# A change to a kernel

A Trainium2 kernel in raw Bass. Each change is traced through the code before it is run; then its result is given, and at the end why.

## The inputs

From the reference program:

~~~python
kernel_name = 'mk_gnn_preln_d2_gnn_r8_5d7da8'
~~~

The reference program's inputs, by name, type and shape:

~~~text
x: float32 [6250, 512]
src: int32 [100000]
dst: int32 [100000]
edge_attr_4: float32 [100000, 4]
edge_attr_8: float32 [100000, 8]
L0_gnn_W0: float32 [512, 512]
L0_gnn_b0: float32 [512]
L0_gnn_lw0: float32 [512, 512]
L0_gnn_lb0: float32 [512]
L0_gnn_g0: float32 [512]
L0_gnn_be0: float32 [512]
L0_gnn_W1: float32 [512, 512]
L0_gnn_b1: float32 [512]
L0_gnn_lw1: float32 [512, 512]
L0_gnn_lb1: float32 [512]
L0_gnn_g1: float32 [512]
L0_gnn_be1: float32 [512]
L0_gnn_pw: float32 [512, 512]
L0_gnn_pb: float32 [512]
L1_gnn_W_up0: float32 [128, 128]
L1_gnn_W_up1: float32 [128, 128]
L1_gnn_W_mlp1: float32 [8, 64]
L1_gnn_W_mlp2: float32 [64, 64]
L1_gnn_W_mlp3: float32 [64, 64]
L1_gnn_W_mlp4: float32 [64, 512]
L1_gnn_W_out0: float32 [256, 128]
L1_gnn_W_out1: float32 [256, 128]
~~~

## The kernel

This version passes the check below. Parts that the changes do not touch are left out, as marked.

~~~python
from contextlib import ExitStack
import concourse.bass as bass
from concourse import mybir
P = 128
N, D, E = 6250, 512, 100000
NW = (N + P - 1) // P
NPAD = NW * P
TAIL = N - (NW - 1) * P
NT = 784
NG = NT // 2
NB = 8
NF = 4
NU = 4
KC = D // P
HID = 64
RB = 8
EPS = 1e-5
SILU_2MOM = 1.679177
AVG = 10.0
ALU = mybir.AluOpType
ACT = mybir.ActivationFunctionType
F32 = mybir.dt.float32
BF16 = mybir.dt.bfloat16
F16 = mybir.dt.float16
I32 = mybir.dt.int32
X = mybir.AxisListType.X
def build(nc, a, out):
    with ExitStack() as ctx:
        def sb(name, shape, dt=F32):
            return ctx.enter_context(nc.sbuf_tensor(name, shape, dt))
        def sem(name):
            return ctx.enter_context(nc.semaphore(name))
        def dram(name, shape, dt=F32):
            return nc.dram_tensor(name, shape, dt).ap()
        hid_d = dram("hid_d", (NG, P, P))
        tab_d = [dram("tab0_d", (NPAD, 2 * D), F16), dram("tab1_d", (NPAD, 2 * D), F16)]
        r0_d = dram("r0_d", (NPAD, D))
        x1_d = dram("x1_d", (NPAD, D))
        up_d = dram("up_d", (NPAD, D))
        ext_d = dram("ext_d", (2, NG))
        rng_d = dram("rng_d", (NW, 2), I32)
        bank = [ctx.enter_context(nc.psum_tensor(f"bank{i}", [P, D], F32)) for i in range(8)]
        src_i = sb("src_i", [P, NT], I32)
        dst_f = sb("dst_f", [P, NT])
        y_t = sb("y_t", [P, NT * 4])
        ident = sb("ident", [P, P])
        iota = sb("iota", [P, P])
        iota_w = sb("iota_w", [P, P])
        zeros = sb("zeros", [P, D], BF16)
        eps = sb("eps", [P, 1])
        rdeg = sb("rdeg", [P, NW])
        dinv = sb("dinv", [P, NW])
        dinv2 = sb("dinv2", [P, NW])
        rng = sb("rng", [1, 2 * NW], I32)
        dup = sb("dup", [P, 2, NW])
        dse = sb("dse", [P, 2, NW])
        rse = sb("rse", [P, 2, NW])
        bound = sb("bound", [P, 2, 8])
        dense_w = sb("dense_w", [P, 5, KC, D])
        W = {k: dense_w[:, i, :, :] for i, k in enumerate(("W0", "lw0", "W1", "lw1", "pw"))}
# ... lines 61 to 68 left out
        ring_h = ring[:, :].bitcast(F16).rearrange("p (b k n) -> p b k n", b=NB, k=2)
        ring_u = ring[:, 0:NU * 2 * D].rearrange("p (b k n) -> p b k n", b=NU, k=2)
        early = [ring[:, i * NT:(i + 1) * NT] for i in range(5)]
        dst_i, hi_i, lo_i = (t.bitcast(I32) for t in early[0:3])
        hi_f, lo_f = early[3:5]
        dst_g = ring[0:NG // 4, 5 * NT:5 * NT + 1024].bitcast(I32)
# ... lines 75 to 95 left out
        tn = sb("tn", [P, 2, D])
        t32 = sb("t32", [P, 2, D])
        tout = sb("tout", [P, 2, 2 * D], F16)
# ... lines 99 to 104 left out
        idx = sb("idx", [P, NB, 2], I32)
# ... lines 106 to 109 left out
        AT = sb("AT", [P, 8, P])
# ... lines 111 to 127 left out
        def s(name):
            return sem(name)
# ... lines 130 to 132 left out
        s_cst, s_wz, s_wsc, s_rcol = s("constants_ready"), s("weights_zeroed"), s("weights_scaled"), s("ranges_ready")
# ... lines 134 to 139 left out
        x_in = [s(f"x_in{i}") for i in range(2)]
# ... lines 141 to 144 left out
        n_g, n_t32, n_hi = s("norm_times_g"), s("norm_table_f32"), s("norm_table_high")
        def peeled(eng, stages):
            depth = max(d for d, _ in stages)
            for w in range(depth + 1):
                for d, f in stages:
                    if w - d >= 0:
                        f(w - d)
            with eng.Fori(depth + 1, NW) as w:
                for d, f in stages:
                    f(w - d)
            for w in range(NW, NW + depth):
                for d, f in stages:
                    if w - d < NW:
                        f(w - d)
        def after(eng, sm, w, per=1):
            if isinstance(w, int):
                if w > 0:
                    eng.wait_ge(sm, w * per)
            else:
                eng.wait_ge(sm, w * per)
        def looped(eng, body, n):
            body(0)
            with eng.Fori(1, n) as i:
                body(i)
        def rows(t, w):
            return t[w * P:(w + 1) * P, :] if isinstance(w, int) else t[bass.ds(w * P, P), :]
        def col(t, w):
            return t[:, w:w + 1] if isinstance(w, int) else t[:, bass.ds(w, 1)]
        def window_range(eng, w):
            at = w * 2
            if isinstance(w, int):
                la, ha = rng[0:1, at:at + 1], rng[0:1, at + 1:at + 2]
            else:
                la, ha = rng[0:1, bass.ds(at, 1)], rng[0:1, bass.ds(w * 2 + 1, 1)]
            return eng.value_load(la, min_val=0, max_val=NG - 2), eng.value_load(ha, min_val=2, max_val=NG)
        def pick(eng, sel, lo, hi, body):
            if hi - lo == 1:
                body(lo)
                return
            mid = (lo + hi) // 2
            with eng.If(sel < mid):
                pick(eng, sel, lo, mid, body)
            with eng.Else():
                pick(eng, sel, mid, hi, body)
        def over_windows(eng, window):
            window(0)
            window(1)
            with eng.Fori(2, NW - 1) as w:
                window(w)
            window(NW - 1)
        block = ctx.enter_context(nc.Block())
        def gcn_sems(L):
            names = ("used", "onehot", "arrived", "sum_done", "agg_ready", "self_in", "self_high", "self_done",
                     "turned", "at_a", "at_b", "dense_done", "y_read", "relu_done", "r_stored", "tab_stored",
                     "stats", "std", "scale", "tn", "t32", "high", "tout", "r0_in", "xs_ready", "xs_turned", "xT_ready",
                     "proj_done", "x_in", "x1_ready", "x1_stored", "h_ready", "h_turned", "hT_ready", "up_done",
                     "up_ready", "up_stored")
            S = {k: s(f"gcn{L}_{k}") for k in names}
            S["got"] = [s(f"gcn{L}_gathered{k}") for k in range(NF)]
            return S
        G = [gcn_sems(0), gcn_sems(1)]
        w_bank = [[bank[2], bank[3]], [bank[7], bank[5]]]
        m_bank = [bank[4], bank[6]]
        M = {k: s("tp_" + k) for k in (
            "idx_ready", "w_done", "w13", "t2", "q0", "p2", "u_used", "w_read", "onehot", "seg_done",
            "sum_done", "mA", "mB", "turned", "mT_a", "mT_b", "o_done", "x1_in", "out_ready", "stored")}
        M["got"] = [s(f"tp_gathered{k}") for k in range(NU)]
        M["hid_in"] = [s(f"tp_hidden_in{k}") for k in range(2)]
        @block.sync
        def _(sp):
            for t, k in ((src_i[:, :], "src_t"), (dst_i, "dst_t"), (dst_g, "dst_g"), (y_t[:, :], "ea_t")):
                sp.dma_start(t, a[k]).then_inc(s_edge, 16)
            for k in bia:
                sp.dma_start(bia[k][:, :], a[k].rearrange("(a d) -> a d", a=1).broadcast_to([P, D])).then_inc(s_small, 16)
            sp.dma_start(wup[:, 0, :], a["W_up0"]).then_inc(s_small, 16)
            sp.dma_start(wup[:, 1, :], a["W_up1"]).then_inc(s_small, 16)
            sp.dma_start(wo[:, 0:2, :], a["W_out0"].rearrange("(c p) n -> p c n", p=P)).then_inc(s_small, 16)
            sp.dma_start(wo[:, 2:4, :], a["W_out1"].rearrange("(c p) n -> p c n", p=P)).then_inc(s_small, 16)
            sp.wait_ge(s_wz, 3)
            for t, k, n in ((w1, "W_mlp1", RB), (w2, "W_mlp2", HID), (w3, "W_mlp3", HID)):
                for h in range(2):
                    sp.dma_start(t[h * n:(h + 1) * n, h * HID:(h + 1) * HID], a[k]).then_inc(s_small, 16)
            for h in range(2):
                for c, f in enumerate((0, 2, 1, 3)):
                    sp.dma_start(w4[h * HID:(h + 1) * HID, c * P:(c + 1) * P],
                                 a["W_mlp4"][:, f * P:(f + 1) * P]).then_inc(s_small, 16)
# ... lines 231 to 240 left out
            def load_x(j):
                for b in range(2):
                    if not isinstance(j, int) or j > 0:
                        sp.wait_ge(n_h, j * 2 - 1 + b)
                    sp.dma_start(xin[:, b, :], a["x"][bass.ds((j * 2 + b) * P, P), :]).then_inc(x_in[b], 16)
            def store_table(j):
                for b in range(2):
                    sp.wait_ge(n_out, j * 2 + 1 + b)
                    sp.dma_start(tab_d[0][bass.ds((j * 2 + b) * P, P), :], tout[:, b, :]).then_inc(t_st[b], 16)
            load_x(0)
            with sp.Fori(0, NW // 2 - 1) as j:
                load_x(j + 1)
                store_table(j)
            sp.wait_ge(n_h, NW - 2)
            sp.dma_start(xin[0:TAIL, 0, :], a["x"][N - TAIL:N, :]).then_inc(x_in[0], 16)
            store_table(NW // 2 - 1)
            sp.wait_ge(n_out, NW)
            sp.dma_start(tab_d[0][(NW - 1) * P:, :], tout[:, 0, :]).then_inc(t_st[0], 16)
            sp.wait_ge(t_st[0], 16 * (NW // 2 + 1))
            sp.wait_ge(t_st[1], 16 * (NW // 2))
            for L in range(2):
                S = G[L]
                def self_rows(w, S=S, L=L):
                    after(sp, S["self_done"], w)
                    sp.dma_start(tw[:, :], rows(tab_d[L], w)).then_inc(S["self_in"], 16)
                def store_r(w, S=S):
                    sp.wait_ge(S["relu_done"], w + 1)
                    sp.dma_start(rows(r0_d, w), r[:, :]).then_inc(S["r_stored"], 16)
                def store_tab(w, S=S):
                    sp.wait_ge(S["tout"], w + 1)
                    sp.dma_start(rows(tab_d[1], w), tout[:, 0, :]).then_inc(S["tab_stored"], 16)
                def load_r0(w, S=S):
                    after(sp, S["xs_ready"], w)
                    sp.dma_start(r0w[:, :], rows(r0_d, w)).then_inc(S["r0_in"], 16)
                def load_x(w, S=S):
                    after(sp, S["x1_ready"], w)
                    if isinstance(w, int) and w == NW - 1:
                        sp.dma_start(xw[0:TAIL, :], a["x"][N - TAIL:N, :]).then_inc(S["x_in"], 16)
                    else:
                        sp.dma_start(xw[:, :], rows(a["x"], w)).then_inc(S["x_in"], 16)
                def store_x1(w, S=S):
                    sp.wait_ge(S["x1_ready"], w + 1)
                    sp.dma_start(rows(x1_d, w), x1[:, :]).then_inc(S["x1_stored"], 16)
                def store_up(w, S=S):
                    sp.wait_ge(S["up_ready"], w + 1)
                    sp.dma_start(rows(up_d, w), uo[:, :]).then_inc(S["up_stored"], 16)
                c = sp.alloc_register(f"sp_gcn{L}_count")
                sp.reg_mov(c, 1)
                def relay(w, S=S, c=c):
                    lo, hi = window_range(sp, w)
                    with sp.Fori(lo, hi) as g:
                        n = sp.snap(c)
                        def arrived(b):
                            sp.wait_ge(S["got"][b], sp.snap((n + (NF - 1)) // NF * 32))
                            sp.nop().then_inc(S["arrived"], 1)
                            sp.reg_add(c, c, 1)
                        pick(sp, sp.snap(n % NF), 0, NF, arrived)
                def load_ef(j):
                    for b in range(2):
                        if not isinstance(j, int) or j > 0:
                            sp.wait_ge(m1, j * 2 - 1 + b)
                        sp.dma_start(ef[:, b, :], a["ef_t"][:, bass.ds((j * 2 + b) * D, D)]).then_inc(ef_in[b], 16)
                def store_hid(j):
                    for b in range(2):
                        sp.wait_ge(a3, j * 2 + 1 + b)
                        sp.dma_start(hid_d[bass.ds((j * 2 + b) * 4, 4), :, :].rearrange("g p e -> p g e"),
                                     hC[:, b, :].rearrange("p (g e) -> p g e", g=4)).then_inc(hid_out[b], 16)
                if L == 0:
                    peeled(sp, [(0, relay), (0, load_ef), (0, self_rows), (4, store_hid), (3, store_r), (3, store_tab)])
                    sp.wait_ge(S["r_stored"], 16 * NW)
                    sp.wait_ge(S["tab_stored"], 16 * NW)
                else:
                    peeled(sp, [(0, relay), (0, self_rows), (2, load_r0), (5, store_x1), (4, load_x), (7, store_up)])
                    sp.wait_ge(S["x1_stored"], 16 * NW)
                    sp.wait_ge(S["up_stored"], 16 * NW)
            sp.wait_ge(hid_out[0], 16 * (NG // 8))
            sp.wait_ge(hid_out[1], 16 * (NG // 8))
            c = sp.alloc_register("sp_tp_count")
            sp.reg_mov(c, 1)
            def hidden(w):
                lo, hi = window_range(sp, w)
                with sp.Fori(lo, hi) as g:
                    n = sp.snap(c)
                    def load(b):
                        sp.wait_ge(M["w_done"], n)
                        sp.reg_add(c, c, 1)
                        sp.dma_start(hid[:, b, :], hid_d[bass.ds(g, 1), :, :].rearrange("g p e -> p (g e)")).then_inc(
                            M["hid_in"][b], 16)
                    pick(sp, sp.snap(n % 2), 0, 2, load)
            def load_x1(w):
                after(sp, M["out_ready"], w)
                sp.dma_start(xw[:, :], rows(x1_d, w)).then_inc(M["x1_in"], 16)
            def store_out(w):
                sp.wait_ge(M["out_ready"], w + 1)
                if isinstance(w, int) and w == NW - 1:
                    sp.dma_start(out[N - TAIL:N, :], x1[0:TAIL, :]).then_inc(M["stored"], 16)
                else:
                    sp.dma_start(rows(out, w), x1[:, :]).then_inc(M["stored"], 16)
            peeled(sp, [(0, hidden), (2, store_out), (1, load_x1)])
            sp.wait_ge(M["stored"], 16 * NW)
        @block.gpsimd
        def _(g_):
            g_.iota(iota_i[:, :], [[1, P]], base=0, channel_multiplier=0).then_inc(s_cst, 1)
            g_.iota(pid_i[:, :], [[1, 1]], base=0, channel_multiplier=1).then_inc(s_cst, 1)
            g_.iota(asc_i[:, :], [[1, NG]], base=1, channel_multiplier=0).then_inc(s_cst, 1)
            g_.iota(wlo_i[:, :], [[1, 1]], base=0, channel_multiplier=P).then_inc(s_cst, 1)
            g_.memset(eps[:, :], EPS).then_inc(s_cst, 1)
            g_.memset(zeros[:, :], 0.0).then_inc(s_cst, 1)
            g_.memset(w1[:, :], 0.0).then_inc(s_wz, 1)
            g_.memset(w2[:, :], 0.0).then_inc(s_wz, 1)
            g_.memset(w3[:, :], 0.0).then_inc(s_wz, 1)
            def norm_tiles(j, bs):
                for b in bs:
                    g_.wait_ge(n_t, j * 2 + 1 + b)
                    g_.tensor_tensor(tn[:, b, :], tn[:, b, :], bia["g0"][:, :], ALU.mult).then_inc(n_g, 1)
                for b in bs:
                    g_.wait_ge(n_hi, j * 2 + 1 + b)
                    g_.tensor_tensor(tout[:, b, D:], t32[:, b, :], tout[:, b, 0:D], ALU.subtract).then_inc(n_out, 1)
            looped(g_, lambda j: norm_tiles(j, (0, 1)), NW // 2)
            norm_tiles(NW // 2, (0,))
            def gathers(S, table, name, buffers, ring_v, idx_t, idx_by_pool):
                c = g_.alloc_register(f"pool_{name}_count")
                g_.reg_mov(c, 1)
                d = g_.alloc_register(f"pool_{name}_issued")
                g_.reg_mov(d, 0)
                def body(w):
                    lo, hi = window_range(g_, w)
                    with g_.Fori(lo, hi) as g:
                        n = g_.snap(c)
                        if idx_by_pool:
                            g_.wait_ge(S["u_used"], n)
                        else:
                            g_.wait_ge(S["onehot"], n)
                            g_.reg_add(c, c, 1)
                            g_.wait_ge(S["arrived"], n)
                            g_.reg_add(d, d, 1)
                        def gather(b):
                            if idx_by_pool:
                                g_.tensor_copy(idx_t[:, b, :], src_i[:, bass.ds(g * 2, 2)]).then_inc(S["idx_ready"], 1)
                                g_.wait_ge(S["idx_ready"], c)
                                g_.reg_add(c, c, 1)
                            for k in range(2):
                                g_.indirect_dma_start(ring_v[:, b, k, :], None, table,
                                                      bass.IndirectOffsetOnAxis(idx_t[:, b, k:k + 1], 0)).then_inc(S["got"][b % len(S["got"])], 16)
                        pick(g_, g_.snap(n % buffers), 0, buffers, gather)
                peeled(g_, [(0, body)])
            g_.wait_ge(s_edge, 64)
            g_.wait_ge(s_rld, 16)
            g_.wait_ge(t_st[0], 16 * (NW // 2 + 1))
            g_.wait_ge(t_st[1], 16 * (NW // 2))
            gathers(G[0], tab_d[0], "gcn0", NB, ring_h, idx, False)
            g_.wait_ge(G[0]["tab_stored"], 16 * NW)
            gathers(G[1], tab_d[1], "gcn1", NB, ring_h, idx, False)
            g_.wait_ge(G[1]["up_stored"], 16 * NW)
            gathers(M, up_d, "tp", NU, ring_u, idx, True)
        @block.scalar
        def _(ac):
            ac.wait_ge(s_small, 16 * (len(bia) + 4 + 6 + 8))
            ac.mul(w1[:, :], w1[:, :], RB ** -0.5)
            for t in (w2, w3):
                ac.mul(t[:, :], t[:, :], SILU_2MOM * HID ** -0.5)
            ac.mul(w4[:, 0:3 * P], w4[:, 0:3 * P], SILU_2MOM * HID ** -0.5)
            ac.mul(w4[:, 3 * P:], w4[:, 3 * P:], SILU_2MOM * HID ** -0.5 * 3 ** -0.5)
            ac.mul(wup[:, :, :], wup[:, :, :], P ** -0.5)
            ac.mul(wo[:, :, :], wo[:, :, :], (2 * P) ** -0.5 / AVG)
            ac.drain()
            ac.nop().then_inc(s_wsc, 1)
            ac.wait_ge(deg_ready, 1)
            ac.activation(rdeg[:, :], rdeg[:, :], ACT.Sqrt).then_inc(deg_sq, 1)
            def norm_tiles(base, j, bs):
                for b in bs:
                    ac.wait_ge(n_st1, base + 1 + b)
                    ac.activation(mv[:, b, 2:3], mv[:, b, 1:2], ACT.Sqrt, bias=eps[:, 0:1]).then_inc(n_sd1, 1)
                for b in bs:
                    ac.wait_ge(n_rs1, base + 1 + b)
                    ac.activation(hrel[:, b, :], xin[:, b, :], ACT.Relu, bias=mv[:, b, 4:5],
                                  scale=mv[:, b, 3:4]).then_inc(n_h, 1)
                for b in bs:
                    ac.wait_ge(n_st2, base + 1 + b)
                    ac.activation(mv[:, b, 2:3], mv[:, b, 1:2], ACT.Sqrt, bias=eps[:, 0:1]).then_inc(n_sd2, 1)
                for b in bs:
                    ac.wait_ge(n_rs2, base + 1 + b)
                    ac.activation(tn[:, b, :], hrel[:, b, :], ACT.Identity, bias=mv[:, b, 4:5],
                                  scale=mv[:, b, 3:4]).then_inc(n_t, 1)
                for b in bs:
                    ac.wait_ge(n_t32, base + 1 + b)
                    after(ac, t_st[b], j, 16)
                    ac.copy(tout[:, b, 0:D], t32[:, b, :]).then_inc(n_hi, 1)
            looped(ac, lambda j: norm_tiles(j * 2, j, (0, 1)), NW // 2)
            norm_tiles(NW - 1, NW // 2, (0,))
            ac.wait_ge(s_rld, 16)
            for L in range(2):
                S = G[L]
                def self_high(w, S=S, L=L):
                    ac.wait_ge(S["self_in"], (w + 1) * 16)
                    after(ac, S["self_done"], w)
                    ac.mul(hw0[:, :], tw[:, 0:D], col(rse[:, L, :], w)).then_inc(S["self_high"], 1)
                def aggregate(w, S=S, L=L):
                    ac.wait_ge(S["sum_done"], w + 1)
                    after(ac, S["turned"], w)
                    ac.mul(agg[:, :], bank[0][:, :], col(dse[:, L, :], w)).then_inc(S["agg_ready"], 1)
                def copy_at(w, S=S):
                    ac.wait_ge(S["turned"], w + 1)
                    after(ac, S["dense_done"], w)
                    ac.copy(AT[:, 0:4, :], bank[1][:, :].rearrange("p (c n) -> p c n", c=4)).then_inc(S["at_a"], 1)
                def relu_r(w, S=S, L=L):
                    ac.wait_ge(S["y_read"], w + 1)
                    if L == 0:
                        after(ac, S["r_stored"], w, 16)
                    else:
                        after(ac, S["xs_ready"], w)
                    ac.activation(r[:, :], yb[:, :], ACT.Relu).then_inc(S["relu_done"], 1)
                def std(w, S=S):
                    ac.wait_ge(S["stats"], w + 1)
                    ac.activation(mv[:, 0, 2:3], mv[:, 0, 1:2], ACT.Sqrt, bias=eps[:, 0:1]).then_inc(S["std"], 1)
                def scaled(w, S=S):
                    ac.wait_ge(S["scale"], w + 1)
                    ac.activation(tn[:, 0, :], r[:, :], ACT.Identity, bias=mv[:, 0, 4:5],
                                  scale=mv[:, 0, 3:4]).then_inc(S["tn"], 1)
                def high(w, S=S):
                    ac.wait_ge(S["t32"], w + 1)
                    after(ac, S["tab_stored"], w, 16)
                    ac.copy(tout[:, 0, 0:D], t32[:, 0, :]).then_inc(S["high"], 1)
                def copy_xT(w, S=S):
                    ac.wait_ge(S["xs_turned"], w + 1)
                    after(ac, S["proj_done"], w)
                    ac.copy(xT[:, :, :], bank[4][:, :].rearrange("p (c n) -> p c n", c=4)).then_inc(S["xT_ready"], 1)
                def relu_h(w, S=S):
                    ac.wait_ge(S["scale"], w + 1)
                    after(ac, S["h_turned"], w)
                    ac.activation(hrel[:, 0, :], x1[:, :], ACT.Relu, bias=mv[:, 0, 4:5],
                                  scale=mv[:, 0, 3:4]).then_inc(S["h_ready"], 1)
                def copy_hT(w, S=S):
                    ac.wait_ge(S["h_turned"], w + 1)
                    after(ac, S["up_done"], w)
                    ac.copy(hT[:, :, :], bank[6][:, :].rearrange("p (c n) -> p c n", c=4)).then_inc(S["hT_ready"], 1)
                def up_out(w, S=S):
                    ac.wait_ge(S["up_done"], w + 1)
                    after(ac, S["up_stored"], w, 16)
                    ac.copy(uo[:, :], bank[7][:, :]).then_inc(S["up_ready"], 1)
                def act1(j):
                    for b in range(2):
                        ac.wait_ge(m1, j * 2 + 1 + b)
                        if not isinstance(j, int) or j > 0:
                            ac.wait_ge(m2, j * 2 - 1 + b)
                        ac.activation(hA[:, b, :], bank[4 + b][:, :], ACT.Silu).then_inc(a1, 1)
                def act2(j):
                    for b in range(2):
                        ac.wait_ge(m2, j * 2 + 1 + b)
                        if not isinstance(j, int) or j > 0:
                            ac.wait_ge(m3, j * 2 - 1 + b)
                        ac.activation(hB[:, b, :], bank[6 + b][:, :], ACT.Silu).then_inc(a2, 1)
                def act3(j):
                    for b in range(2):
                        after(ac, hid_out[b], j, 16)
                        ac.wait_ge(m3, j * 2 + 1 + b)
                        ac.activation(hC[:, b, :], bank[4 + b][:, :], ACT.Silu).then_inc(a3, 1)
# ... lines 498 to 510 left out
            def weigh(g):
                n = ac.snap(c)
                def pair(u):
# ... lines 514 to 516 left out
                    ac.drain()
                    ac.wait_ge(M["got"][u], ac.snap((n + (NU - 1)) // NU * 32))
                    for k in range(2):
                        ins = ac.mul(q0[:, b, k, :], ring_u[:, u, k, P:2 * P], yg[:, b, 4 * k + 1:4 * k + 2])
                    ins.then_inc(M["q0"], 1)
                    ac.wait_ge(M["w_done"], n + 2)
                    ac.wait_ge(M["u_used"], n + (NU - 1))
                    for k in range(2):
                        ins = ac.mul(w13[:, k, :], w_bank[k][0][:, 0:2 * P], yg[:, b, 4 * k:4 * k + 1])
# ... lines 526 to 535 left out
            def first_pair(w):
                lo, hi = window_range(ac, w)
                ac.reg_mov(lo_r, lo)
                ac.reg_mov(hi_r, hi)
                weigh(lo)
            def rest(w):
                with ac.Fori(ac.snap(lo_r) + 1, ac.snap(hi_r)) as g:
                    weigh(g)
            def keep_a(w):
                ac.wait_ge(M["sum_done"], w + 1)
                after(ac, M["turned"], w)
                ac.copy(mA[:, :], bank[0][:, :]).then_inc(M["mA"], 1)
            def copy_mT(w):
                ac.wait_ge(M["turned"], w + 1)
                after(ac, M["o_done"], w)
                ac.copy(mT[:, 0:4, :], bank[4][:, :].rearrange("p (c n) -> p c n", c=4)).then_inc(M["mT_a"], 1)
            def window(w):
                rest(w)
                if not isinstance(w, int) or w < NW - 1:
                    first_pair(w + 1)
                keep_a(w)
                copy_mT(w)
            first_pair(0)
            over_windows(ac, window)
        @block.vector
        def _(ve):
            ve.wait_ge(s_edge, 64)
            ve.tensor_scalar(hi_i[:, :], dst_i[:, :], 7, None, ALU.arith_shift_right)
            ve.tensor_scalar(lo_i[:, :], dst_i[:, :], 127, None, ALU.bitwise_and)
            ve.tensor_copy(dst_f[:, :], dst_i[:, :])
            for h in range(2):
                dg = dst_g[:, :].rearrange("p (q e) -> p q e", q=4)
                ve.tensor_reduce(ext[:, h, :], dg, X, ALU.min if h == 0 else ALU.max)
            ve.drain()
            ve.nop().then_inc(s_gext, 1)
            ve.tensor_copy(hi_f[:, :], hi_i[:, :])
            ve.tensor_copy(lo_f[:, :], lo_i[:, :])
            ve.wait_ge(s_cst, 6)
            ve.tensor_copy(iota[:, :], iota_i[:, :])
            ve.tensor_copy(pid[:, :], pid_i[:, :])
            ve.tensor_copy(asc[:, :], asc_i[:, :])
            ve.tensor_copy(wlo[:, :], wlo_i[:, :])
            ve.drain()
            ve.tensor_scalar(ident[:, :], iota[:, :], pid[:, 0:1], None, ALU.is_equal)
            ve.wait_ge(s_small, 16 * (len(bia) + 4 + 6 + 8))
            ve.tensor_tensor(bia["b0"][:, :], bia["b0"][:, :], bia["lb0"][:, :], ALU.add)
            ve.tensor_tensor(bia["b1"][:, :], bia["b1"][:, :], bia["lb1"][:, :], ALU.add)
            ve.wait_ge(s_extld, 16)
            ve.tensor_scalar(rcol[:, 4:5], wlo[:, :], float(P), None, ALU.add)
            ve.tensor_scalar(rtmp[:, :], asc[:, :], -1.0, float(NG + 1), ALU.mult, ALU.add)
            ve.drain()
            ve.scalar_tensor_tensor(out=rtmp2[:, :], in0=extb[:, 1, :], scalar=wlo[:, 0:1], in1=rtmp[:, :],
                                    op0=ALU.is_ge, op1=ALU.mult)
# ... lines 589 to 628 left out
            ve.wait_ge(deg_sum, 1)
            ve.tensor_scalar(rdeg[:, :], bank[6][:, 0:NW], 1.0, None, ALU.add).then_inc(deg_ready, 1)
            ve.wait_ge(deg_sq, 1)
            ve.reciprocal(dinv[:, :], rdeg[:, :])
# ... lines 633 to 638 left out
            ve.drain()
            ve.nop().then_inc(deg_ready, 1)
            def stats(src, b):
                ve.bn_stats(st[:, b, :], src)
                ve.drain()
                return ve.bn_aggr(mv[:, b, 0:2], st[:, b, :])
            def scale(b, dcol=None):
                ve.reciprocal(mv[:, b, 3:4], mv[:, b, 2:3])
                ve.drain()
                if dcol is not None:
                    ve.tensor_tensor(mv[:, b, 3:4], mv[:, b, 3:4], dcol, ALU.mult)
                    ve.drain()
                return ve.scalar_tensor_tensor(out=mv[:, b, 4:5], in0=mv[:, b, 0:1], scalar=-1.0, in1=mv[:, b, 3:4],
                                               op0=ALU.mult, op1=ALU.mult)
            def affine(b, dst, g, be, dcol):
                ve.tensor_tensor(tn[:, b, :], tn[:, b, :], g[:, :], ALU.mult)
                ve.drain()
                return ve.scalar_tensor_tensor(out=dst, in0=be[:, :], scalar=dcol, in1=tn[:, b, :],
                                               op0=ALU.mult, op1=ALU.add)
            def norm_tiles(base, j, bs):
                for b in bs:
                    ve.wait_ge(x_in[b], (j + 1) * 16)
                    stats(xin[:, b, :], b).then_inc(n_st1, 1)
                for b in bs:
                    ve.wait_ge(n_sd1, base + 1 + b)
                    scale(b).then_inc(n_rs1, 1)
                for b in bs:
                    ve.wait_ge(n_h, base + 1 + b)
                    stats(hrel[:, b, :], b).then_inc(n_st2, 1)
                for b in bs:
                    ve.wait_ge(n_sd2, base + 1 + b)
                    scale(b, col(dup[:, 0, :], base + b)).then_inc(n_rs2, 1)
                for b in bs:
                    ve.wait_ge(n_g, base + 1 + b)
                    if not isinstance(j, int) or j > 0:
                        ve.wait_ge(n_out, base - 1 + b)
                    ve.scalar_tensor_tensor(out=t32[:, b, :], in0=bia["be0"][:, :], scalar=col(dup[:, 0, :], base + b),
                                            in1=tn[:, b, :], op0=ALU.mult, op1=ALU.add).then_inc(n_t32, 1)
            looped(ve, lambda j: norm_tiles(j * 2, j, (0, 1)), NW // 2)
            norm_tiles(NW - 1, NW // 2, (0,))
            ve.wait_ge(s_rld, 16)
            for L in range(2):
                S = G[L]
                c = ve.alloc_register(f"dve_gcn{L}_count")
                ve.reg_mov(c, 1)
                ve.tensor_copy(iota_w[:, :], iota[:, :])
                def onehots(w, S=S, c=c):
                    lo, hi = window_range(ve, w)
                    ve.drain()
                    with ve.Fori(lo, hi) as g:
                        n = ve.snap(c)
                        ve.wait_ge(S["used"], n)
                        ve.tensor_copy(idx[:, bass.ds(n % NB, 1), :].rearrange("p b k -> p (b k)"),
                                       src_i[:, bass.ds(g * 2, 2)])
                        ve.tensor_tensor(ohp[:, bass.ds(n % NB, 1), :, :].rearrange("p b k e -> p (b k) e"),
                                         iota_w[:, :].unsqueeze(1).broadcast_to([P, 2, P]),
                                         dst_f[:, bass.ds(g * 2, 2)].unsqueeze(2).broadcast_to([P, 2, P]),
                                         ALU.is_equal).then_inc(S["onehot"], 1)
                        ve.reg_add(c, c, 1)
                    ve.drain()
                    ve.tensor_scalar(iota_w[:, :], iota_w[:, :], float(P), None, ALU.add)
                def self_rows(w, S=S, L=L):
                    ve.wait_ge(S["self_high"], w + 1)
                    after(ve, S["turned"], w)
                    ve.scalar_tensor_tensor(out=hw[:, :], in0=tw[:, D:], scalar=col(rse[:, L, :], w), in1=hw0[:, :],
                                            op0=ALU.mult, op1=ALU.add)
                    ve.drain()
                    ve.wait_ge(S["agg_ready"], w + 1)
                    ve.scalar_tensor_tensor(out=agg[:, :], in0=hw[:, :], scalar=col(dinv2, w), in1=agg[:, :],
                                            op0=ALU.mult, op1=ALU.add).then_inc(S["self_done"], 1)
                def copy_at(w, S=S):
                    ve.wait_ge(S["turned"], w + 1)
                    after(ve, S["dense_done"], w)
                    ve.tensor_copy(AT[:, 4:8, :], bank[2][:, :].rearrange("p (c n) -> p c n", c=4)).then_inc(S["at_b"], 1)
                def add_bias(w, S=S, L=L):
                    ve.wait_ge(S["dense_done"], w + 1)
                    after(ve, S["relu_done"], w)
                    ve.tensor_tensor(yb[:, :], bank[3][:, :], bia["b0" if L == 0 else "b1"][:, :],
                                     ALU.add).then_inc(S["y_read"], 1)
                def second_norm(w, S=S):
                    ve.wait_ge(S["relu_done"], w + 1)
                    stats(r[:, :], 0).then_inc(S["stats"], 1)
                    ve.wait_ge(S["std"], w + 1)
                    scale(0, col(dup[:, 1, :], w)).then_inc(S["scale"], 1)
                    ve.wait_ge(S["tn"], w + 1)
                    affine(0, t32[:, 0, :], bia["g1"], bia["be1"], col(dup[:, 1, :], w)).then_inc(S["t32"], 1)
                    ve.wait_ge(S["high"], w + 1)
                    ve.tensor_tensor(tout[:, 0, D:], t32[:, 0, :], tout[:, 0, 0:D], ALU.subtract).then_inc(S["tout"], 1)
                def project_in(w, S=S):
                    ve.wait_ge(S["relu_done"], w + 1)
                    ve.wait_ge(S["r0_in"], (w + 1) * 16)
                    after(ve, S["xs_turned"], w)
                    ve.tensor_tensor(xs[:, :], r[:, :], r0w[:, :], ALU.add).then_inc(S["xs_ready"], 1)
                def residual(w, S=S):
                    ve.wait_ge(S["x_in"], (w + 1) * 16)
                    ve.wait_ge(S["proj_done"], w + 1)
                    after(ve, S["x1_stored"], w, 16)
                    after(ve, S["h_ready"], w)
                    ve.tensor_tensor(x1[:, :], bank[5][:, :], bia["pb"][:, :], ALU.add)
                    ve.drain()
                    ve.tensor_tensor(x1[:, :], x1[:, :], xw[:, :], ALU.add).then_inc(S["x1_ready"], 1)
                    ve.drain()
                    stats(x1[:, :], 0).then_inc(S["stats"], 1)
                    ve.wait_ge(S["std"], w + 1)
                    scale(0).then_inc(S["scale"], 1)
                if L == 0:
                    peeled(ve, [(0, onehots), (2, copy_at), (1, self_rows), (3, add_bias), (3, second_norm)])
# ... lines 746 to 790 left out
            def first_pair(w):
                lo, hi = window_range(ve, w)
                ve.reg_mov(lo_r, lo)
                ve.reg_mov(hi_r, hi)
                messages(lo)
            def rest(w):
                with ve.Fori(ve.snap(lo_r) + 1, ve.snap(hi_r)) as g:
                    messages(g)
                ve.drain()
                ve.tensor_scalar(iota_w[:, :], iota_w[:, :], float(P), None, ALU.add)
                ve.drain()
            def keep_b(w):
                ve.wait_ge(M["sum_done"], w + 1)
                after(ve, M["turned"], w)
                ve.tensor_copy(mB[:, :], bank[1][:, :]).then_inc(M["mB"], 1)
            def copy_mT(w):
                ve.wait_ge(M["turned"], w + 1)
                after(ve, M["o_done"], w)
                ve.tensor_copy(mT[:, 4:8, :], m_bank[1][:, :].rearrange("p (c n) -> p c n", c=4)).then_inc(M["mT_b"], 1)
            def finish(w):
                ve.wait_ge(M["x1_in"], (w + 1) * 16)
                ve.wait_ge(M["o_done"], w + 1)
                after(ve, M["stored"], w, 16)
                ve.tensor_tensor(x1[:, 0:P], xw[:, 0:P], bank[6][:, 0:P], ALU.add)
                ve.tensor_tensor(x1[:, P:].rearrange("p (v m) -> p v m", m=3), xw[:, P:].rearrange("p (v m) -> p v m", m=3),
                                 bank[6][:, P:].rearrange("p (m v) -> p v m", m=3), ALU.add).then_inc(M["out_ready"], 1)
            def window(w):
                rest(w)
                if not isinstance(w, int) or w > 0:
                    finish(w - 1)
                if not isinstance(w, int) or w < NW - 1:
                    first_pair(w + 1)
                keep_b(w)
                copy_mT(w)
# ... lines 825 to 829 left out
        def _(pe):
            pe.wait_ge(s_wsc, 1)
            def touch(t, n, start):
                return pe.matmul(t, zeros[:, 0:P], zeros[:, 0:n], start=start, stop=not start, skip_group_check=True)
            def degrees(j, b):
                pe.wait_ge(oh_rdy, j * 2 + 1 + b)
                for t in range(8):
                    ins = pe.matmul(bank[6][:, 0:NW], ohl[:, b, t, :], ohh[:, b, t, :], start=False, stop=False,
                                    skip_group_check=True)
                ins.then_inc(oh_used, 1)
            def histogram(j):
                degrees(j, 0)
                degrees(j, 1)
            touch(bank[6][:, 0:NW], NW, True)
            looped(pe, histogram, NT // 16)
            touch(bank[6][:, 0:NW], NW, False).then_inc(deg_sum, 1)
            pe.wait_ge(s_big, 16 * len(W))
            pe.wait_ge(deg_ready, 1)
            pe.wait_ge(s_rld, 16)
            for L in range(2):
                S = G[L]
                WC, WL = (W["W0"], W["lw0"]) if L == 0 else (W["W1"], W["lw1"])
                c = pe.alloc_register(f"pe_gcn{L}_count")
                pe.reg_mov(c, 1)
                pe.nop().then_inc(S["used"], NB)
                pe.nop().then_inc(S["arrived"], NF)
                def edge_sum(w, S=S, c=c):
                    lo, hi = window_range(pe, w)
                    after(pe, S["agg_ready"], w)
                    touch(bank[0][:, :], D, True)
                    with pe.Fori(lo, hi) as g:
                        n = pe.snap(c)
                        pe.wait_ge(S["arrived"], n + NF)
                        at = pe.snap(n % NB * 2)
                        for k in range(2):
                            for h in range(2):
                                ins = pe.matmul(bank[0][:, :], ohp_k[:, bass.ds(at + k, 1), :].rearrange("p b n -> p (b n)"),
                                                ring_k[:, bass.ds((at + k) * 2 + h, 1), :].rearrange("p b n -> p (b n)"),
                                                start=False, stop=False, skip_group_check=True)
                        ins.then_inc(S["used"], 1)
                        pe.reg_add(c, c, 1)
                    touch(bank[0][:, :], D, False).then_inc(S["sum_done"], 1)
                def turn(w, S=S):
                    pe.wait_ge(S["self_done"], w + 1)
                    after(pe, S["at_a"], w)
                    after(pe, S["at_b"], w)
                    for i in range(8):
                        sr = (agg if i < 4 else hw)[:, (i % 4) * P:(i % 4 + 1) * P]
                        ins = pe.transpose(bank[1 + i // 4][:, (i % 4) * P:(i % 4 + 1) * P], sr, ident[:, :])
                    ins.then_inc(S["turned"], 1)
                def dense(w, S=S, WC=WC, WL=WL):
                    pe.wait_ge(S["at_a"], w + 1)
                    pe.wait_ge(S["at_b"], w + 1)
                    after(pe, S["y_read"], w)
                    for i in range(8):
                        ins = pe.matmul(bank[3][:, :], AT[:, i, :], (WC if i < 4 else WL)[:, i % 4, :],
                                        start=(i == 0), stop=(i == 7))
                    ins.then_inc(S["dense_done"], 1)
                def turn_xs(w, S=S):
                    pe.wait_ge(S["xs_ready"], w + 1)
                    after(pe, S["xT_ready"], w)
                    for i in range(4):
                        ins = pe.transpose(bank[4][:, i * P:(i + 1) * P], xs[:, i * P:(i + 1) * P], ident[:, :])
                    ins.then_inc(S["xs_turned"], 1)
                def project(w, S=S):
                    pe.wait_ge(S["xT_ready"], w + 1)
                    after(pe, S["x1_ready"], w)
                    for i in range(4):
                        ins = pe.matmul(bank[5][:, :], xT[:, i, :], W["pw"][:, i, :], start=(i == 0), stop=(i == 3))
                    ins.then_inc(S["proj_done"], 1)
                def turn_h(w, S=S):
                    pe.wait_ge(S["h_ready"], w + 1)
                    after(pe, S["hT_ready"], w)
                    for i in range(4):
                        sr = hrel[:, 0, 0:P] if i == 0 else hrel[:, 0, P:].rearrange("p (u m) -> p m u", m=3)[:, i - 1, :]
                        ins = pe.transpose(bank[6][:, i * P:(i + 1) * P], sr, ident[:, :])
                    ins.then_inc(S["h_turned"], 1)
                def up(w, S=S):
                    pe.wait_ge(S["hT_ready"], w + 1)
                    after(pe, S["up_ready"], w)
                    for i in range(4):
                        ins = pe.matmul(bank[7][:, i * P:(i + 1) * P], hT[:, i, :], wup[:, min(i, 1), :], start=True, stop=True)
                    ins.then_inc(S["up_done"], 1)
                def layer1(j):
                    for b in range(2):
# ... lines 915 to 920 left out
                def layer2(j):
                    for b in range(2):
                        pe.wait_ge(a1, j * 2 + 1 + b)
                        if not isinstance(j, int) or j > 0:
                            pe.wait_ge(a2, j * 2 - 1 + b)
                        pe.matmul(bank[6 + b][:, :], w2[:, :], hA[:, b, :], start=True, stop=True).then_inc(m2, 1)
# ... lines 927 to 986 left out
            def weights_ahead():
                n = pe.snap(c)
                def step(b):
                    edge_weights(n, b)
                    sum_pair(n - 1, 1 - b)
                pick(pe, pe.snap(n % 2), 0, 2, step)
                pe.reg_add(c, c, 1)
            def window(w):
                lo, hi = window_range(pe, w)
                after(pe, M["mA"], w)
                after(pe, M["mB"], w)
                touch(bank[0][:, :], D, True)
                touch(bank[1][:, :], D, True)
                if not isinstance(w, int) or w > 0:
                    turn_m(w - 1)
                with pe.Fori(lo + 1, hi) as g:
                    weights_ahead()
                if not isinstance(w, int) or w > 0:
                    out_product(w - 1)
                if not isinstance(w, int) or w < NW - 1:
                    weights_ahead()
                else:
                    n = pe.snap(c)
                    pick(pe, pe.snap(n % 2), 0, 2, lambda b: sum_pair(n - 1, 1 - b))
                touch(bank[0][:, :], D, False)
                touch(bank[1][:, :], D, False).then_inc(M["sum_done"], 1)
# ... lines 1013 to 1017 left out
_SHORT = {"W0": "L0_gnn_W0", "b0": "L0_gnn_b0", "lb0": "L0_gnn_lb0", "g0": "L0_gnn_g0", "be0": "L0_gnn_be0",
# ... lines 1019 to 1022 left out
def kernel(**inputs):
# ... lines 1024 to 1041 left out
    for name, v in laid.items():
        v = _np.ascontiguousarray(v)
        arrays[f"in_{name}_dram"] = v
        args[name] = nc.dram_tensor(f"in_{name}_dram", v.shape, _mybir.dt.from_np(v.dtype), kind="ExternalInput").ap()
    out = nc.dram_tensor("out_0_dram", (N, D), _mybir.dt.float32, kind="ExternalOutput").ap()
# ... lines 1047 to 1050 left out
~~~

## The check

Each version is built for the chip and then run in the instruction-level simulator with its race detector on. The run must end, and the outputs must be finite and agree with the reference within bounds. A version can fail by a data race, a semaphore race, a deadlock, NaN or inf, wrong values, a read of memory that it has not written, or a refusal by the build. The simulator fills memory that was never written with NaN and refuses most reads of bytes that still belong to an earlier tile. The race detector takes semaphore waits and drains, with what follows from them, as order. Queue order serves between TensorE's matmuls and transposes, except in the row-tile case below; on another engine it does not order a compute instruction's write after an earlier compute instruction's read, whatever the distance. It also counts as data races, when nothing orders them, two engines on one PSUM bank and 32-partition quadrant, reads included; two matmuls from different row tiles of one tiling mode into one bank and quadrant; and two Pool instructions in which different Q7 cores both read or both write the same 16 partitions, the cores being counted from each operand's start partition. A wait on an engine's compute instruction covers its earlier compute instructions. Most reads of SBUF or PSUM bytes last written under another tensor's name are refused, padding included.

## Change 1, to the kernel above

~~~diff
--- before.py
+++ after.py
@@ -9,7 +9,6 @@
 NT = 784
 NG = NT // 2
 NB = 8
-NF = 4
 NU = 4
 KC = D // P
 HID = 64
@@ -40,7 +39,7 @@
         ext_d = dram("ext_d", (2, NG))
         rng_d = dram("rng_d", (NW, 2), I32)
         bank = [ctx.enter_context(nc.psum_tensor(f"bank{i}", [P, D], F32)) for i in range(8)]
-        src_i = sb("src_i", [P, NT], I32)
+        src_i = sb("src_i", [P, NT + 2], I32)
         dst_f = sb("dst_f", [P, NT])
         y_t = sb("y_t", [P, NT * 4])
         ident = sb("ident", [P, P])
@@ -194,13 +193,15 @@
             window(NW - 1)
         block = ctx.enter_context(nc.Block())
         def gcn_sems(L):
-            names = ("used", "onehot", "arrived", "sum_done", "agg_ready", "self_in", "self_high", "self_done",
-                     "turned", "at_a", "at_b", "dense_done", "y_read", "relu_done", "r_stored", "tab_stored",
-                     "stats", "std", "scale", "tn", "t32", "high", "tout", "r0_in", "xs_ready", "xs_turned", "xT_ready",
-                     "proj_done", "x_in", "x1_ready", "x1_stored", "h_ready", "h_turned", "hT_ready", "up_done",
-                     "up_ready", "up_stored")
+            names = ("used", "idx_ready", "onehot", "arrived", "sum_done", "agg_ready", "self_in", "self_high",
+                     "self_done", "turned", "at_a", "at_b", "dense_done", "y_read", "relu_done", "stats", "std", "scale")
+            if L == 0:
+                names += ("r_stored", "tab_stored", "tn", "t32", "high", "tout")
+            else:
+                names += ("r0_in", "xs_ready", "xs_turned", "xT_ready", "proj_done", "x_in", "x1_ready", "x1_stored",
+                          "h_ready", "h_turned", "hT_ready", "up_done", "up_ready", "up_stored")
             S = {k: s(f"gcn{L}_{k}") for k in names}
-            S["got"] = [s(f"gcn{L}_gathered{k}") for k in range(NF)]
+            S["got"] = [s(f"gcn{L}_gathered{k}") for k in range(NB)]
             return S
         G = [gcn_sems(0), gcn_sems(1)]
         w_bank = [[bank[2], bank[3]], [bank[7], bank[5]]]
@@ -212,7 +213,7 @@
         M["hid_in"] = [s(f"tp_hidden_in{k}") for k in range(2)]
         @block.sync
         def _(sp):
-            for t, k in ((src_i[:, :], "src_t"), (dst_i, "dst_t"), (dst_g, "dst_g"), (y_t[:, :], "ea_t")):
+            for t, k in ((src_i[:, 0:NT], "src_t"), (dst_i, "dst_t"), (dst_g, "dst_g"), (y_t[:, :], "ea_t")):
                 sp.dma_start(t, a[k]).then_inc(s_edge, 16)
             for k in bia:
                 sp.dma_start(bia[k][:, :], a[k].rearrange("(a d) -> a d", a=1).broadcast_to([P, D])).then_inc(s_small, 16)
@@ -291,10 +292,10 @@
                     with sp.Fori(lo, hi) as g:
                         n = sp.snap(c)
                         def arrived(b):
-                            sp.wait_ge(S["got"][b], sp.snap((n + (NF - 1)) // NF * 32))
+                            sp.wait_ge(S["got"][b], sp.snap((n + (NB - 1)) // NB * 32))
                             sp.nop().then_inc(S["arrived"], 1)
                             sp.reg_add(c, c, 1)
-                        pick(sp, sp.snap(n % NF), 0, NF, arrived)
+                        pick(sp, sp.snap(n % NB), 0, NB, arrived)
                 def load_ef(j):
                     for b in range(2):
                         if not isinstance(j, int) or j > 0:
@@ -346,6 +347,7 @@
             g_.iota(wlo_i[:, :], [[1, 1]], base=0, channel_multiplier=P).then_inc(s_cst, 1)
             g_.memset(eps[:, :], EPS).then_inc(s_cst, 1)
             g_.memset(zeros[:, :], 0.0).then_inc(s_cst, 1)
+            g_.memset(src_i[:, NT:], 0).then_inc(s_cst, 1)
             g_.memset(w1[:, :], 0.0).then_inc(s_wz, 1)
             g_.memset(w2[:, :], 0.0).then_inc(s_wz, 1)
             g_.memset(w3[:, :], 0.0).then_inc(s_wz, 1)
@@ -358,41 +360,60 @@
                     g_.tensor_tensor(tout[:, b, D:], t32[:, b, :], tout[:, b, 0:D], ALU.subtract).then_inc(n_out, 1)
             looped(g_, lambda j: norm_tiles(j, (0, 1)), NW // 2)
             norm_tiles(NW // 2, (0,))
-            def gathers(S, table, name, buffers, ring_v, idx_t, idx_by_pool):
+            def gathers(S, table, name, buffers, ring_v, idx_t):
                 c = g_.alloc_register(f"pool_{name}_count")
                 g_.reg_mov(c, 1)
-                d = g_.alloc_register(f"pool_{name}_issued")
-                g_.reg_mov(d, 0)
                 def body(w):
                     lo, hi = window_range(g_, w)
                     with g_.Fori(lo, hi) as g:
                         n = g_.snap(c)
-                        if idx_by_pool:
-                            g_.wait_ge(S["u_used"], n)
-                        else:
-                            g_.wait_ge(S["onehot"], n)
+                        g_.wait_ge(S["u_used"], n)
+                        def gather(b):
+                            g_.tensor_copy(idx_t[:, b, :], src_i[:, bass.ds(g * 2, 2)]).then_inc(S["idx_ready"], 1)
+                            g_.wait_ge(S["idx_ready"], c)
                             g_.reg_add(c, c, 1)
-                            g_.wait_ge(S["arrived"], n)
-                            g_.reg_add(d, d, 1)
-                        def gather(b):
-                            if idx_by_pool:
-                                g_.tensor_copy(idx_t[:, b, :], src_i[:, bass.ds(g * 2, 2)]).then_inc(S["idx_ready"], 1)
-                                g_.wait_ge(S["idx_ready"], c)
-                                g_.reg_add(c, c, 1)
                             for k in range(2):
                                 g_.indirect_dma_start(ring_v[:, b, k, :], None, table,
-                                                      bass.IndirectOffsetOnAxis(idx_t[:, b, k:k + 1], 0)).then_inc(S["got"][b % len(S["got"])], 16)
+                                                      bass.IndirectOffsetOnAxis(idx_t[:, b, k:k + 1], 0)).then_inc(S["got"][b], 16)
                         pick(g_, g_.snap(n % buffers), 0, buffers, gather)
+                peeled(g_, [(0, body)])
+            def gathers_ahead(S, table, name):
+                c = g_.alloc_register(f"pool_{name}_count")
+                g_.reg_mov(c, 1)
+                d = g_.alloc_register(f"pool_{name}_copied")
+                g_.reg_mov(d, 0)
+                def body(w):
+                    lo, hi = window_range(g_, w)
+                    n = g_.snap(c)
+                    g_.wait_ge(S["used"], n)
+                    g_.tensor_copy(idx[:, bass.ds(n % NB, 1), :].rearrange("p b k -> p (b k)"),
+                                   src_i[:, bass.ds(lo * 2, 2)]).then_inc(S["idx_ready"], 1)
+                    g_.reg_add(d, d, 1)
+                    with g_.Fori(lo, hi) as g:
+                        n = g_.snap(c)
+                        g_.wait_ge(S["used"], n)
+                        g_.wait_ge(S["idx_ready"], g_.snap(d))
+                        def gather(b):
+                            def row(k):
+                                g_.indirect_dma_start(ring_h[:, b, k, :], None, table,
+                                                      bass.IndirectOffsetOnAxis(idx[:, b, k:k + 1], 0)).then_inc(S["got"][b], 16)
+                            row(0)
+                            g_.wait_ge(S["used"], n + 1)
+                            g_.tensor_copy(idx[:, (b + 1) % NB, :], src_i[:, bass.ds(g * 2 + 2, 2)]).then_inc(S["idx_ready"], 1)
+                            row(1)
+                            g_.reg_add(c, c, 1)
+                            g_.reg_add(d, d, 1)
+                        pick(g_, g_.snap(n % NB), 0, NB, gather)
                 peeled(g_, [(0, body)])
             g_.wait_ge(s_edge, 64)
             g_.wait_ge(s_rld, 16)
             g_.wait_ge(t_st[0], 16 * (NW // 2 + 1))
             g_.wait_ge(t_st[1], 16 * (NW // 2))
-            gathers(G[0], tab_d[0], "gcn0", NB, ring_h, idx, False)
+            gathers_ahead(G[0], tab_d[0], "gcn0")
             g_.wait_ge(G[0]["tab_stored"], 16 * NW)
-            gathers(G[1], tab_d[1], "gcn1", NB, ring_h, idx, False)
+            gathers_ahead(G[1], tab_d[1], "gcn1")
             g_.wait_ge(G[1]["up_stored"], 16 * NW)
-            gathers(M, up_d, "tp", NU, ring_u, idx, True)
+            gathers(M, up_d, "tp", NU, ring_u, idx)
         @block.scalar
         def _(ac):
             ac.wait_ge(s_small, 16 * (len(bia) + 4 + 6 + 8))
@@ -570,7 +591,7 @@
             ve.nop().then_inc(s_gext, 1)
             ve.tensor_copy(hi_f[:, :], hi_i[:, :])
             ve.tensor_copy(lo_f[:, :], lo_i[:, :])
-            ve.wait_ge(s_cst, 6)
+            ve.wait_ge(s_cst, 7)
             ve.tensor_copy(iota[:, :], iota_i[:, :])
             ve.tensor_copy(pid[:, :], pid_i[:, :])
             ve.tensor_copy(asc[:, :], asc_i[:, :])
@@ -688,8 +709,6 @@
                     with ve.Fori(lo, hi) as g:
                         n = ve.snap(c)
                         ve.wait_ge(S["used"], n)
-                        ve.tensor_copy(idx[:, bass.ds(n % NB, 1), :].rearrange("p b k -> p (b k)"),
-                                       src_i[:, bass.ds(g * 2, 2)])
                         ve.tensor_tensor(ohp[:, bass.ds(n % NB, 1), :, :].rearrange("p b k e -> p (b k) e"),
                                          iota_w[:, :].unsqueeze(1).broadcast_to([P, 2, P]),
                                          dst_f[:, bass.ds(g * 2, 2)].unsqueeze(2).broadcast_to([P, 2, P]),
@@ -852,14 +871,14 @@
                 c = pe.alloc_register(f"pe_gcn{L}_count")
                 pe.reg_mov(c, 1)
                 pe.nop().then_inc(S["used"], NB)
-                pe.nop().then_inc(S["arrived"], NF)
                 def edge_sum(w, S=S, c=c):
                     lo, hi = window_range(pe, w)
                     after(pe, S["agg_ready"], w)
                     touch(bank[0][:, :], D, True)
                     with pe.Fori(lo, hi) as g:
                         n = pe.snap(c)
-                        pe.wait_ge(S["arrived"], n + NF)
+                        pe.wait_ge(S["arrived"], n)
+                        pe.wait_ge(S["onehot"], n)
                         at = pe.snap(n % NB * 2)
                         for k in range(2):
                             for h in range(2):
~~~

### Trace

1. The hunks, in order.
- `NF = 4` is removed.
- `src_i` grows to `[P, NT + 2]`.
- `gcn_sems`: adds `idx_ready`, splits the names by layer, `got` goes from 4 to `NB` = 8.
- The `src_t` load targets `src_i[:, 0:NT]`.
- `relay` uses `NB` for slot and threshold.
- New Pool `memset(src_i[:, NT:], 0)` increments `s_cst`.
- `gathers` keeps the tp path only; new `gathers_ahead` copies `idx` on Pool and touches `used`, `idx_ready`, `got`, `ring_h`.
- `ve.wait_ge(s_cst, 7)`.
- The VectorE copy into `idx` is removed.
- TensorE loses the `arrived` preload and waits `arrived >= n` and `onehot >= n`.

2. Semaphore names. Does a layer look up a missing key? Most lookups sit inside stage functions, made only when called. On SP, both layers call `self_rows`, L = 0 calls `store_r`, `store_tab` and L = 1 the other set; `relu_r` branches on L. The lists for ScalarE, TensorE and VectorE's L = 1 are left out. Count: before 2 × (37 + 4) = 82; after (18 + 6 + 8) + (18 + 13 + 8) = 71. The total shrinks.

3. Constants. Pool increments `s_cst` by four iotas and three memsets: 7, matching the new wait. The load covers columns 0..783 and the memset 784..785, disjoint. Growth is 8 bytes a partition. The value 0 is an int32 memset into SBUF, legal for Pool.

4. Padding read. With `g = 391` the look-ahead reads `ds(784, 2)`, inside 786 columns and written under the name `src_i`. Is the memset ordered before that Pool read? VectorE waits `s_cst >= 7`, then increments `n_st1`, which leads through `n_t` to `g_.wait_ge(n_t, ...)` on Pool. That chain closes it.

5. `relay` and `got`. Pair n uses slot `n % 8` and adds 32. Thresholds `(n + 7) // 8 * 32`: n = 1, slot 1, 32; n = 8, slot 0, 32; n = 9, slot 1, 64; n = 16, slot 0, 64. They match. Can pair 9's increments meet the wait for pair 1? Pair 9 is issued after `used >= 9`, which follows TensorE's pair 1, `arrived >= 1` and SP's wait. Ordered, and each slot has its own semaphore. The dropped Pool wait on `arrived` served the four shared semaphores only.

6. TensorE. `arrived` starts at 0 and reaches n after pair n. The one-hot was covered through Pool's removed `onehot` wait; `pe.wait_ge(S["onehot"], n)` now covers `ohp`. `used` is 8 plus pairs consumed. Deadlock? Between `row(0)` and `row(1)` of pair n Pool waits `used >= n + 1`, meaning pair n − 7 consumed, whose gathers were issued long before. At n = 1..7 the preload meets it. No cycle.

7. Ring and `idx` reuse inside a window. The gather into ring slot `n % 8` waits `used >= n`: pair n − 8 consumed. The look-ahead writes `idx` slot `(b + 1) % 8`, last read by the gathers of pair n − 7; `used >= n + 1` follows their completion through `got` and `arrived`. `row(1)` reads slot b, not b + 1. Both hold.

8. `idx_ready` by hand. Window 0: head copy A writes slot 1, count 1, d = 1. Trip n = 1 waits `idx_ready >= 1`, copy B writes slot 2, count 2, d = 2. Trip n = 2 waits for 2, covering B. In general d equals copies issued, so each trip waits for all copies so far. The reads of `idx` by the gathers are covered.

9. Window boundary. Suppose window 0 has m pairs; `window_range` bounds `lo` at NG − 2 and `hi` at 2 or more, and `first_pair` assumes at least one pair. Take m = 9 as an example. The last trip n = 9, b = 1, issues `g_.tensor_copy(idx[:, (b + 1) % NB, :], ...)` into slot 2, count 10, then `row(1)`, and leaves c = 10, d = 10. `body(1)` then runs `g_.wait_ge(S["used"], n)` with n = 10 and `g_.tensor_copy(idx[:, bass.ds(n % NB, 1), :]...` into slot 2 again. Two writes land on the same 8 bytes of all 128 partitions.

10. What orders them? Between them stand a DMA issue, register adds, the `value_load`s of `window_range`, and `used >= 10`. That wait has the same value as `used >= n + 1` made before the look-ahead copy, so it follows pair 2's consumption and says nothing of the look-ahead's completion. The first wait on `idx_ready` comes after the head copy: `>= 11`. No drain stands between. The Trainium skill, "GPSIMD Engine Reference", states that completion gates only what waits on the instruction's semaphore and does not hold back the next Pool instruction; its warning is about different cores. Here both copies start at partition 0, so each core writes its own 16 partitions twice, and the different-cores clause of the check is not what fires. The check's list of order is waits and drains, with queue order granted between TensorE instructions; neither covers this write after write. The values differ when adjacent windows share a pair (`hi * 2` against the new `lo * 2`), so the order matters. Doubt remains: the check's explicit denial of queue order names a write after a read, and a same-core write after a write is not named.

11. A semaphore race on `idx_ready`? The wait `>= 11` needs every copy issued so far; the only incrementer is Pool and later copies come after the wait. One set of increments meets it. Closed.

12. Layer boundary. The last look-ahead of layer 0 writes slot `(N + 1) % 8` and nothing waits for its `G[0]["idx_ready"]` increment. Layer 1's head copy writes slot 1; its first trip waits `G[1]["idx_ready"] >= 1`, and a wait on an engine's compute instruction covers its earlier compute instructions, so only a coincidence with slot 1 repeats the fault. Layer-0 gathers are ordered before by `tab_stored`. The tp `gathers` code is the old Pool path, with the same possible coincidence on slot 1.

13. Operands. The head copy writes SBUF at a register offset, int32, from partition 0, reading `ds(lo * 2, 2)` with `lo <= 390`; legal for Pool. `wait_ge` takes a snapped value. With the VectorE copy gone, `onehots` keeps `used >= n` for `ohp`, and no wait left with the copy.

14. Weighing. Counts, thresholds and bounds agree, and no deadlock appears. The one open point is the pair of Pool writes to `idx` slot `(m + 1) % 8` at every window boundary, first met between windows 0 and 1 of layer 0, on every schedule, with no wait or drain between them. The forecast is a data race there; if same-core queue order is accepted for write after write, the head copy lands last and the version passes.

Verdict before the run: it fails with a data race (chance of passing: 36 in 100).

### Result

The version failed with a data race.

~~~text
RaceCondition: Single-core race (core 0)
WRITE(idx) without proper synchronization with prior op WRITE(idx) which is Pool instruction #284, but this WRITE is only synchronized with Pool instructions through #281.
Prior Instruction I-2775 :  PL TensorCopy out=[dt.int32@idx_set+4:[[16, 128], [1, 2]]] in=[dt.int32@src_i_set:R[Pool_tmp_2782][[786, 128], [1, 2]]]  update:S[gcn0_idx_ready]++1
Current Instruction I-2970 :  PL TensorCopy out=[dt.int32@idx_set:R[Pool_tmp_2983][[16, 128], [1, 2]]] in=[dt.int32@src_i_set:R[Pool_tmp_2975][[786, 128], [1, 2]]]  update:S[gcn0_idx_ready]++1
~~~

## Trying a fix

Steps 9 and 10 found this fault. I-2775, Pool #284, is the look-ahead copy into `idx`; I-2970 is the next window's head copy, synchronized only through #281. The head copy needs a wait on `idx_ready`; step 12's layer boundaries leave the last copy equally unwaited.

~~~diff
--- before.py
+++ after.py
@@ -387,4 +387,6 @@
                     n = g_.snap(c)
                     g_.wait_ge(S["used"], n)
+                    if not isinstance(w, int) or w > 0:
+                        g_.wait_ge(S["idx_ready"], g_.snap(d))
                     g_.tensor_copy(idx[:, bass.ds(n % NB, 1), :].rearrange("p b k -> p (b k)"),
                                    src_i[:, bass.ds(lo * 2, 2)]).then_inc(S["idx_ready"], 1)
@@ -406,4 +408,5 @@
                         pick(g_, g_.snap(n % NB), 0, NB, gather)
                 peeled(g_, [(0, body)])
+                g_.wait_ge(S["idx_ready"], g_.snap(d))
             g_.wait_ge(s_edge, 64)
             g_.wait_ge(s_rld, 16)
~~~

At each later head copy `d` equals all copies issued, so the new wait completes the last look-ahead before the same slot is written again. The wait after `peeled` does the same before layer 1 and the tp gathers. Every counted increment comes from an earlier Pool copy, so neither wait can deadlock. The remaining risk is a second race hidden by the first, such as one in code left out. Chance of passing: 85 in 100.

The patched version passed the check.

The run confirms that the two waits on `idx_ready` together satisfy the check; the patched version was not run on a chip. They cure the fault by a completion wait and give up only the chance that the head copy overlaps the last look-ahead. The wait after `peeled` was not tested alone, and it is needed only where that copy's slot is written again at once. The look-ahead design stays.

## Why change 1 failed

The rule comes from the message: a Pool write needs a wait or a drain that covers an earlier Pool write to the same bytes, and queue order does not count. Before the change VectorE wrote one `idx` slot per pair in the GCN layers, and the next write of a slot came eight pairs later, behind `used`. Chip harm is not settled: the warning in the Trainium skill, "GPSIMD Engine Reference", is about different cores, while here both copies start at partition 0 and each core writes its own partitions twice.

The trace in hindsight. Steps 9 and 10 decided it. Step 2 is false in "(18 + 13 + 8) = 71": layer 1 adds 14 names, so 32 + 40 = 72, still below 82. Step 14 is false in "no wait or drain between them": as step 10 says, the wait on `used` stands there, but it does not cover the look-ahead copy. The result settles step 10's doubt: the check does not accept same-core queue order for a write after a write. Step 12's slot-1 coincidence was not shown by any run, and the patched version closes it with the wait after `peeled`. Step 9's m = 9 was an example. Step 10's differing values rested on window ranges computed in left-out lines, and step 2 on left-out stage lists.

To carry over. When a change adds a look-ahead write into the next ring slot and also a priming write at the head of each outer trip, check whether both hit the same slot at the boundary. On Pool, the check asks that a semaphore wait, direct or through other waits, or a drain cover the first write before the second.
